# A change to a kernel

A Trainium2 kernel in raw Bass. Each change is traced through the code before it is run; then its result is given, and at the end why.

## The inputs

From the reference program:

~~~python
kernel_name = 'mk_conv_preact_d4_conv_nchw16_e4bbe3'
~~~

The reference program's inputs, by name, type and shape:

~~~text
x: float32 [16, 16, 256, 256]
L0_conv_weight: float32 [16, 16, 3, 3]
L1_conv_W1: float32 [4, 1, 3, 3]
L1_conv_b1: float32 [4]
L1_conv_Wred: float32 [1, 4, 1, 1]
L1_conv_bred: float32 [1]
L1_conv_Wspan: float32 [9, 1, 1, 1]
L1_conv_bspan: float32 [9]
L1_conv_W2: float32 [16, 64, 3, 3]
L1_conv_b2: float32 [16]
L1_conv_Weca: float32 [3]
L2_conv_w: float32 [16]
L2_conv_b: float32 [1]
~~~

## The kernel

This version passes the check below. Parts that the changes do not touch are left out, as marked.

~~~python
from contextlib import ExitStack
import concourse.bass as bass
from concourse import mybir
IMAGES, CHANNELS, SIDE = 16, 16, 256
FEATURES = 4
BLOCK = 8
BLOCKS = SIDE // BLOCK
HALF = BLOCKS // 2
PAD = SIDE + 2
PIXELS = SIDE * SIDE
PAIRS = BLOCKS // 2
P = 128
GROUPS = 4
ROW_N = CHANNELS * PAD
EULER = 2.718281828459045
XSLOTS = 2
WINDOW = 6
# ... lines 18 to 23 stand in the diff
def window_pairs(s):
    if s == 0:
# ... lines 26 to 35 left out
        for part in range(PARTS):
# ... lines 37 to 41 left out
PASSES, REST = pass_table()
def build(nc, x, consts, n_scr, out):
# ... lines 44 to 48 left out
    with ctx:
        def sb(name, shape):
            return ctx.enter_context(nc.sbuf_tensor(name, shape, f32))
        def sem(name):
            return ctx.enter_context(nc.semaphore(name))
        xt = sb("xt", [P, XSLOTS * BLOCKS, PAD])
        rt = sb("rt", [P, 4, 2, GROUPS * PAD])
        hs = sb("hs", [P, 2 * BLOCK * PAD])
        near_t = sb("near_t", [P, RING_T, PAD])
        near_b = sb("near_b", [P, RING_B + 2, PAD])
        ft = sb("ft", [P, GROUPS, 2, PAD])
        fb = sb("fb", [P, GROUPS, 2, SIDE])
        ti = sb("ti", [P, GROUPS, 2, SIDE])
# ... lines 62 to 71 stand in the diff
        wq = sb("wq", [P, 32])
        wab = sb("wab", [P, 2, 2, 3, 32])
        w2 = sb("w2", [P, 2, TAPS, 32])
        wl = sb("wl", [P, P])
        wls = sb("wls", [P, P])
        avg = sb("avg", [P, 5, P])
        ident = sb("ident", [P, P])
        bcol = sb("bcol", [P, 6])
        zero = sb("zero", [P, 129])
        expo = sb("expo", [P, 2])
        bnx, bn1, bn3 = (sb(n, [P, PAIRS, 6]) for n in ("bnx", "bn1", "bn3"))
        mvh, gsh, tvh = sb("mvh", [P, 2]), sb("gsh", [P, 4]), sb("tvh", [P, 4])
        mvt, gst, tvt = sb("mvt", [P, 2]), sb("gst", [P, 4]), sb("tvt", [P, 4])
        rs = [sb(f"rs{k}", [P, 2]) for k in range(4)]
        nb0 = sb("nb0", [P, 1])
        sv_new, sv = sb("sv_new", [P, 4]), sb("sv", [P, 4])
# ... lines 88 to 92 left out
        gate = sb("gate", [P, 1])
        ad = sb("ad", [P, 2])
        ab = sb("ab", [P, 2])
# ... lines 96 to 100 left out
        lim = sb("lim", [P, 4])
        inv = sb("inv", [P, 1])
        binv = sb("binv", [P, 1])
# ... lines 104 to 118 stand in the diff
        x_stats, x1_stats, x3_stats = sem("x_stats"), sem("x1_stats"), sem("x3_stats")
        stat_ready, group_ready, var_ready, rstd_ready = (
            [sem(f"{n}_{k}") for k in range(4)] for n in ("stat_ready", "group_ready", "var_ready", "rstd_ready"))
# ... lines 122 to 129 stand in the diff
        nt_loaded = [sem("near_t_even_loaded"), sem("near_t_odd_loaded")]
        nb_loaded = [sem("near_b_even_loaded"), sem("near_b_odd_loaded")]
        c_summed, c_used = sem("c_summed"), sem("c_used")
        pool_ready, logit_ready, glog_ready, gexp_ready = sem("pool_ready"), sem("logit_ready"), sem("glog_ready"), sem("gexp_ready")
        wl_ready, bias2_ready = sem("wl_ready"), sem("bias2_ready")
# ... lines 135 to 146 stand in the diff
        def windows(d):
            return range(2 * d, min(2 * d + 2, WINDOWS))
        def landed(bottom, t):
# ... lines 150 to 155 left out
        def loaded(t):
            return 16 * R_DMAS * sum(len(windows(v % STEPS)) for v in range(t % 2, t + 1, 2))
        def blocks(img, b, n):
            at = (img % XSLOTS) * BLOCKS + b
# ... lines 160 to 170 stand in the diff
            loads = [(w0[:, :, :], consts["w0"]), (w1[:, :, :], consts["w1"]), (wq[:, :], consts["wq"]),
                     (wab[:, :, :, :, :], consts["wab"]), (w2[:, :, :, :], consts["w2"]),
                     (wl[:, :], consts["wl"]), (avg[:, :, :], consts["avg"]), (ident[:, :], consts["ident"]),
                     (bcol[:, :], consts["bcol"])]
# ... lines 175 to 186 stand in the diff
                for dx in range(3):
                    up, down = 32 * dx, 32 * dx + 16
                    last, first, cols = xt[112:128, :, :], xt[0:16, :, :], slice(dx, dx + SIDE)
# ... lines 190 to 193 left out
                    for at, b, rows, src, n_blocks in parts:
                        sp.dma_start(halo[half][at:at + 16, b:b + n_blocks, :],
                                     rows[:, src:src + n_blocks, cols]).then_inc(halo_loaded[half], 16)
            def near_top(i, d):
                t = i * STEPS + d
                sp.wait_ge(ti_made, t + 1)
                for s in windows(d):
# ... lines 201 to 235 stand in the diff
            for row in (0, SIDE + 1):
                sp.dma_start(n_scr[row, :].rearrange("(p w) -> p w", w=129), zero[0:ROW_N // 129, :]).then_inc(borders_in, 16)
# ... lines 238 to 244 stand in the diff
            fills = [(zero[:, :], 0.0), (expo[:, :], -0.5), (euler[:, :], EULER), (ft[:, :, :, :], 0.0),
                     (near_t[:, :, :], 0.0), (near_b[:, :, :], 0.0)]
# ... lines 247 to 250 left out
            def rstd(img, k, src):
                pool.wait_ge(var_ready[k], img + 1)
                nc.gpsimd.tensor_tensor(rs[k][:, :], src[:, 2:4], expo[:, :], ALU.pow).then_inc(rstd_ready[k], 1)
# ... lines 254 to 266 stand in the diff
                for s in windows(d):
                    for slot, pair in window_pairs(s):
                        need(pool, c_summed, i * UNITS + ((pair - RING_B) // 4 + 1 if pair >= RING_B else 0))
# ... lines 270 to 302 stand in the diff
            pe.wait_ge(const_made, MADE)
            def group_stats(img, k, small, mv, mats):
                pe.wait_ge(stat_ready[k], img + 1)
                for m, mat in enumerate(mats):
                    last = nc.tensor.matmul(small[:, 2 * m:2 * m + 2], avg[:, mat, :], mv[:, :], start=True, stop=True)
# ... lines 308 to 315 stand in the diff
                kind = 0 if half == 0 else n == 1 and 2 or 1
                for g in range(GROUPS):
                    for a in range(2):
                        row = 32 * (2 * turn + a)
                        last = nc.tensor.matmul(psum[32 * g:32 * g + 32, a, 0:SIDE * n], w1[row:row + 30, kind, :],
# ... lines 321 to 378 left out
            def head_groups(n):
                if n is not None:
                    group_stats(n, 0, small_h, mvh, (0, 1))
            def head_bias(n):
                if n is not None:
                    pe.wait_ge(w0_ready, (n + 1) * 4)
                    for k in range(3):
                        nc.tensor.matmul(small_h[:, 8:9], w0s[:, k, :], gsh[:, 0:1], start=(k == 0), stop=False)
                    nc.tensor.matmul(small_h[:, 8:9], w0s[0:96, 3, :], gsh[0:96, 2:3], start=False, stop=True).then_inc(bias0_ready, 1)
            def tail_logit(t):
                pe.wait_ge(ti_made, (t + 1) * STEPS)
                pe.wait_ge(pool_ready, t + 1)
                nc.tensor.matmul(small_t[:, 0:1], avg[:, 4, :], pooled[:, 0:1], start=True, stop=True).then_inc(logit_ready, 1)
# ... lines 392 to 425 stand in the diff
                    pe.wait_ge(halo_loaded[0], (n + 1) * HALO_DMAS * 16)
                if q == 1:
                    pe.wait_ge(nb0_ready, n + 1)
# ... lines 429 to 431 left out
                at = (n % XSLOTS) * BLOCKS + 2 * q
                for k in range(3):
                    nc.tensor.matmul(psum[:, q % 2, :], w0s[:, k, :], xt[:, at:at + 2, k:k + SIDE], start=(k == 0), stop=False)
                b = 2 * q % HALF
                nc.tensor.matmul(psum[:, q % 2, :], w0s[0:96, 3, :], halo[2 * q // HALF][:, b:b + 2, :],
# ... lines 437 to 448 stand in the diff
                    if t is not None:
# ... lines 450 to 454 left out
                        if q == 3:
# ... lines 456 to 479 stand in the diff
            act.wait_ge(const_made, MADE)
            nc.scalar.preload_act_table_set("mish")
            def top(i, d, turn):
# ... lines 483 to 506 left out
            def output(i, u):
                act.wait_ge(c_summed, i * UNITS + u + 1)
                nc.scalar.activation(psum[:, 2 + u % 2, :], psum[:, 2 + u % 2, :], ACT.Mish, bias=bcol[:, 2:3],
                                     accum_out=msum[:, u:u + 1]).then_inc(c_used, 1)
            def outputs(i, passes):
                for u, k in passes:
# ... lines 513 to 570 stand in the diff
            V.memset(tvh[:, :], 1.0)
            V.memset(tvt[:, :], 1.0)
# ... lines 573 to 575 left out
            HEAD, TAIL = 0, 1
            def link(side, ins):
                linked[side] += 1
                ins.then_inc(chain[side], 1)
                dve.wait_ge(chain[side], linked[side])
# ... lines 581 to 584 left out
            def aggregate(side, img, done, bn, dst):
                dve.wait_ge(done, (img + 1) * PAIRS)
                link(side, V.bn_aggr(dst, bn[:, :, :].rearrange("p a b -> p (a b)")))
            def group_rstd(side, img, k, sets):
                small, gs, tv = ((small_h, gsh, tvh), (small_t, gst, tvt))[side]
                dve.wait_ge(group_ready[k], img + 1)
                link(side, V.tensor_copy(gs[:, 0:2 * sets], small[:, 0:2 * sets]))
                for s in range(sets):
                    last = V.scalar_tensor_tensor(out=tv[:, s:s + 1], in0=gs[:, 2 * s:2 * s + 1], scalar=gs[:, 2 * s:2 * s + 1],
                                                  in1=gs[:, 2 * s + 1:2 * s + 2], op0=ALU.mult, op1=ALU.subtract)
                link(side, last)
                V.tensor_scalar(tv[:, 2:2 + sets], tv[:, 0:sets], -1.0, 1e-5, ALU.mult, ALU.add).then_inc(var_ready[k], 1)
                dve.wait_ge(rstd_ready[k], img + 1)
            def inverted(i, d, part):
# ... lines 599 to 603 left out
                if part == 0:
# ... lines 605 to 607 left out
                    V.tensor_tensor(dst, src, qt[:, :, 0:n, :], ALU.mult).then_inc(ab_mult, 1)
                else:
# ... lines 610 to 616 stand in the diff
                V.scalar_tensor_tensor(out=mvh[:, 1:2], in0=mvh[:, 0:1], scalar=mvh[:, 0:1], in1=mvh[:, 1:2],
                                       op0=ALU.mult, op1=ALU.add).then_inc(stat_ready[0], 1)
            def head_weights(n):
                group_rstd(HEAD, n, 0, 2)
                for k in range(3):
                    V.tensor_scalar(w0s[:, k, :], w0[:, k, :], rs[0][:, 0:1], None, ALU.mult).then_inc(w0_ready, 1)
                V.tensor_scalar(w0s[:, 3, :], w0[:, 3, :], rs[0][:, 1:2], None, ALU.mult).then_inc(w0_ready, 1)
            def head_bias(n):
                dve.wait_ge(bias0_ready, n + 1)
                V.tensor_scalar(nb0[:, :], small_h[:, 8:9], -1.0, None, ALU.mult).then_inc(nb0_ready, 1)
# ... lines 627 to 630 left out
            def tail_gate(t):
                dve.wait_ge(logit_ready, t + 1)
                V.tensor_scalar(glog[:, :], small_t[:, 0:1], -1.0 / PIXELS, None, ALU.mult).then_inc(glog_ready, 1)
                dve.wait_ge(gexp_ready, t + 1)
# ... lines 635 to 667 stand in the diff
                V.tensor_reduce(mnmx[:, 1, k:k + 1], psum[:, 2 + k % 2, :], AX.X, ALU.min).then_inc(z_used, 1)
            def limits(t):
                dve.wait_ge(z_used, (t + 1) * PAIRS * 2)
# ... lines 671 to 682 left out
                link(TAIL, V.scalar_tensor_tensor(out=lim[:, 2:4], in0=lim[:, 0:2], scalar=0.1, in1=lim[:, 0:2],
                                                  op0=ALU.mult, op1=ALU.max))
# ... lines 685 to 699 stand in the diff
                    if t is not None:
# ... lines 701 to 704 left out
                        if q == 4:
# ... lines 706 to 772 stand in the diff
    w0 = np.zeros((P, 4, P), np.float32)
# ... lines 774 to 795 left out
        at = 32 * g
# ... lines 797 to 830 left out
    avg = np.zeros((P, 5, P), np.float32)
    wl = np.zeros((P, P), np.float32)
# ... lines 833 to 867 left out
    n_scr = nc.dram_tensor("normalised", [SIDE + 2, ROW_N], f32, kind="Internal").ap()
# ... lines 869 to 872 left out
~~~

## The check

Each version is built for the chip and then run in the instruction-level simulator with its race detector on. The run must end, and the outputs must be finite and agree with the reference within bounds. A version can fail by a data race, a semaphore race, a deadlock, NaN or inf, wrong values, a read of memory that it has not written, or a refusal by the build. The simulator fills memory that was never written with NaN and refuses most reads of bytes that still belong to an earlier tile. The race detector takes semaphore waits and drains, with what follows from them, as order. Queue order serves between TensorE's matmuls and transposes, except in the row-tile case below; on another engine it does not order a compute instruction's write after an earlier compute instruction's read, whatever the distance. It also counts as data races, when nothing orders them, two engines on one PSUM bank and 32-partition quadrant, reads included; two matmuls from different row tiles of one tiling mode into one bank and quadrant; and two Pool instructions in which different Q7 cores both read or both write the same 16 partitions, the cores being counted from each operand's start partition. A wait on an engine's compute instruction covers its earlier compute instructions. Most reads of SBUF or PSUM bytes last written under another tensor's name are refused, padding included.

## Change 1, to the kernel above

~~~diff
--- before.py
+++ after.py
@@ -18,6 +18,12 @@
 WINDOWS = 21
 STEPS = (WINDOWS + 1) // 2
 PARTS = 4
+Y_SLOTS = 4
+X_SEMS = 8
+N_SLOTS = 4
+N_PARTS = 8
+OUT_STEPS = {4: (0, 1, 2), 5: (3, 4, 5), 6: (6, 7)}
+X_STEPS = {7: range(0, 6), 8: range(6, 11), 9: range(11, 16)}
 RING_T, RING_B = 16, 18
 UNITS = 16
 TAPS = 6
@@ -62,10 +68,9 @@
         qt = sb("qt", [P, GROUPS, 2, SIDE])
         halo = [hs[0:96, 0:HALF * SIDE].rearrange("p (b w) -> p b w", w=SIDE),
                 rt[0:96, :, :, :].rearrange("p a h w -> p (a h w)")[:, 0:HALF * SIDE].rearrange("p (b w) -> p b w", w=SIDE)]
-        n_stage = hs[:, :].rearrange("p (a b w) -> p a b w", a=2, w=PAD)
-        yt = ti[:, :, :, :].rearrange("p g a w -> p (g a w)").rearrange("p (k w) -> p k w", w=512)
+        n_stage = hs[:, :].rearrange("p (a b w) -> p a b w", a=N_SLOTS, w=PAD)
+        yt = sb("yt", [P, Y_SLOTS, 512])
         junk = [hs[:, SIDE * k:SIDE * (k + 1)] for k in range(16)]
-        junk += [t[:, g, a, :] for t in (qt, fb) for g in range(GROUPS) for a in range(2)]
         w0 = sb("w0", [P, 4, P])
         w0s = sb("w0s", [P, 4, P])
         w1 = sb("w1", [P, 3, 32])
@@ -104,15 +109,14 @@
         cst = sb("cst", [P, 1])
         vs = sb("vs", [P, SIDE])
         acc = sb("acc", [P, 2 * SIDE])
-        half_sum = sb("half_sum", [P, SIDE])
         dots = sb("dots", [P, BLOCKS])
         osc = sb("osc", [P, BLOCKS])
         obi = sb("obi", [P, BLOCKS])
         gm3 = sb("gm3", [P, 4])
         psum = ctx.enter_context(nc.psum_tensor("psum", [P, 8, 512], f32))
-        small_h, small_t = psum[:, 1, :], psum[:, 5, :]
+        small_h, small_t, small_y = psum[:, 1, :], psum[:, 5, :], psum[:, 3, 256:]
         consts_in, borders_in, const_made = sem("consts_in"), sem("borders_in"), sem("const_made")
-        x_loaded = [sem("x_even_loaded"), sem("x_odd_loaded")]
+        x_loaded = [sem(f"x_{k}_loaded") for k in range(X_SEMS)]
         x_wrapped = sem("x_wrapped")
         halo_loaded = [sem("halo_top_loaded"), sem("halo_bottom_loaded")]
         chain = [sem("chain_head"), sem("chain_tail")]
@@ -122,8 +126,8 @@
         w0_ready, bias0_ready, nb0_ready = sem("w0_ready"), sem("bias0_ready"), sem("nb0_ready")
         l0_summed, l0_used = sem("l0_summed"), sem("l0_used")
         n_coef, n_made = sem("n_coef"), sem("n_made")
-        n_stored = [sem("n_stored_even"), sem("n_stored_odd")]
-        r_loaded = [sem(f"r_{k}_loaded") for k in range(2)]
+        n_stored = [sem(f"n_{k}_stored") for k in range(N_SLOTS)]
+        r_loaded = [[sem(f"r_{h}_{k}_loaded") for k in range(2)] for h in ("top", "bottom")]
         f_summed, ft_made, fb_made = sem("f_summed"), sem("ft_made"), sem("fb_made")
         q_summed, q_made = sem("q_summed"), sem("q_made")
         ab_summed, ab_mult, ti_made = sem("ab_summed"), sem("ab_mult"), sem("ti_made")
@@ -135,12 +139,12 @@
         z_summed, z_used = sem("z_summed"), sem("z_used")
         ext_ready, ext_turned, ext_wide, lim_ready = sem("ext_ready"), sem("ext_turned"), sem("ext_wide"), sem("lim_ready")
         coef2_ready, y_summed, y_used, y_added = sem("coef2_ready"), sem("y_summed"), sem("y_used"), sem("y_added")
-        x2_made, leaky_made = sem("x2_made"), sem("leaky_made")
+        gate_ready, x2_made, leaky_made = sem("gate_ready"), sem("x2_made"), sem("leaky_made")
         acc_added, means_read, vs_made = sem("acc_added"), sem("means_read"), sem("vs_made")
         swap_summed, coef3_ready, out_stored = sem("swap_summed"), sem("coef3_ready"), sem("out_stored")
         out_made = [sem("out_top_made"), sem("out_bottom_made")]
         MADE = 6
-        HALO_DMAS, OUT_DMAS, R_DMAS = 9, 8, 8
+        HALO_DMAS, OUT_DMAS, R_DMAS = 9, 8, 4
         def need(eng, on, value):
             if value > 0:
                 eng.wait_ge(on, value)
@@ -160,11 +164,16 @@
             return xt[:, at:at + n, 1:SIDE + 1]
         def following(i):
             return i + 1 if i + 1 < IMAGES else None
-        def phases(phase_a, phase_b):
-            phase_b(None, 0)
+        def before(i):
+            return i - 1 if i > 0 else None
+        def phases(features, middle, late):
+            middle(None, 0)
             for i in range(IMAGES):
-                phase_a(i, following(i))
-                phase_b(i, following(i))
+                features(before(i), i, following(i))
+                middle(i, following(i))
+            late(IMAGES - 1)
+        def y_pairs(d, part):
+            return range(8 * d + 2 * part, 8 * d + 2 * part + 2) if d < 2 else ()
         block = ctx.enter_context(nc.Block())
         @block.sync
         def _(sp):
@@ -175,12 +184,12 @@
             for dst, src in loads:
                 sp.dma_start(dst, src).then_inc(consts_in, 16)
             def load_x(n, k):
-                need(sp, x_loaded[k % 2], (n * (PAIRS // 2) + k // 2) * 32)
+                need(sp, x_loaded[k % X_SEMS], (n * (PAIRS // X_SEMS) + k // X_SEMS) * 32)
                 for b in (2 * k, 2 * k + 1):
                     src = x[n:n + 1, :, b * BLOCK:(b + 1) * BLOCK, :]
                     sp.dma_start(xt[:, (n % XSLOTS) * BLOCKS + b, 1:SIDE + 1],
                                  bass.AP(src.tensor, src.offset, [[SIDE, BLOCK], [PIXELS, CHANNELS], [1, SIDE]])
-                                 ).then_inc(x_loaded[k % 2], 16)
+                                 ).then_inc(x_loaded[k % X_SEMS], 16)
             def load_halo(n, half):
                 b0 = (n % XSLOTS) * BLOCKS + half * HALF
                 wrap = (n % XSLOTS) * BLOCKS + (1 - half) * (BLOCKS - 1)
@@ -201,35 +210,38 @@
                     for slot, pair in window_pairs(s):
                         need(sp, c_summed, i * UNITS + ((pair - RING_T) // 4 + 1 if pair >= RING_T else 0))
                         sp.dma_start(near_t[:, pair % RING_T, 1:SIDE + 1], ti[slot::4, :, s % 2, :]).then_inc(nt_loaded[t % 2], 16)
-            def phase_a(i, n):
+            def store_out(t, rows):
+                for half in range(2):
+                    sp.wait_ge(out_made[half], (t + 1) * HALF)
+                for r in rows:
+                    at = (t % XSLOTS) * BLOCKS
+                    sp.dma_start(out[t:t + 1, :, r:SIDE:BLOCK, :].rearrange("a c b w -> (a c) b w"),
+                                 xt[16 * r:16 * r + 16, at:at + BLOCKS, 1:SIDE + 1]).then_inc(out_stored, 16)
+            def features(t, i, n):
                 for d in range(STEPS + 1):
-                    if n is not None and d == 0:
-                        need(sp, out_stored, i * OUT_DMAS * 16)
-                    if n is not None and d < PAIRS // 2:
-                        load_x(n, 2 * d)
-                        load_x(n, 2 * d + 1)
                     if d > 0:
                         near_top(i, d - 1)
-                    if n is not None and d == PAIRS // 2 + 1:
+                    if t is not None and d in OUT_STEPS:
+                        store_out(t, OUT_STEPS[d])
+                    if n is not None and d in X_STEPS:
+                        need(sp, out_stored, i * OUT_DMAS * 16)
+                        for k in X_STEPS[d]:
+                            load_x(n, k)
+                    if n is not None and d == STEPS:
                         sp.wait_ge(x_wrapped, (n + 1) * 2)
                         load_halo(n, 0)
                 if n is not None:
                     sp.wait_ge(f_summed, (i + 1) * STEPS * 4)
                     load_halo(n, 1)
-            def phase_b(t, n):
-                if n is not None:
-                    for k in range(4):
-                        sp.wait_ge(n_made, n * 6 + (2, 4, 5, 6)[k])
-                        sp.dma_start(n_scr[8 * BLOCK * k + 1:8 * BLOCK * (k + 1) + 1, :]
+            def middle(t, n):
+                if n is not None:
+                    for k in range(N_PARTS):
+                        sp.wait_ge(n_made, n * (N_PARTS + N_SLOTS) + (2 * k + 2 if k < N_SLOTS else N_SLOTS + k + 1))
+                        sp.dma_start(n_scr[4 * BLOCK * k + 1:4 * BLOCK * (k + 1) + 1, :]
                                      .rearrange("(b r) (c w) -> (r c) b w", r=BLOCK, c=CHANNELS),
-                                     n_stage[:, k % 2, 0:8, :]).then_inc(n_stored[k % 2], 16)
-                if t is not None:
-                    for half in range(2):
-                        sp.wait_ge(out_made[half], (t + 1) * HALF)
-                    for r in range(BLOCK):
-                        at = (t % XSLOTS) * BLOCKS
-                        sp.dma_start(out[t:t + 1, :, r:SIDE:BLOCK, :].rearrange("a c b w -> (a c) b w"),
-                                     xt[16 * r:16 * r + 16, at:at + BLOCKS, 1:SIDE + 1]).then_inc(out_stored, 16)
+                                     n_stage[:, k % N_SLOTS, :, :]).then_inc(n_stored[k % N_SLOTS], 16)
+            def late(t):
+                store_out(t, range(OUT_DMAS))
             for k in range(PAIRS):
                 load_x(0, k)
             sp.wait_ge(const_made, MADE)
@@ -238,7 +250,7 @@
             sp.wait_ge(x_wrapped, 2)
             load_halo(0, 0)
             load_halo(0, 1)
-            phases(phase_a, phase_b)
+            phases(features, middle, late)
             sp.wait_ge(out_stored, IMAGES * OUT_DMAS * 16)
         @block.gpsimd
         def _(pool):
@@ -254,13 +266,13 @@
             def load_r(i, d):
                 t = i * STEPS + d
                 need(pool, f_summed, 4 * (t - 1))
-                for s in windows(d):
-                    for half in range(2):
+                for half in (1, 0):
+                    for s in windows(d):
                         for g in range(GROUPS):
                             src = n_scr[half * (SIDE // 2) + WINDOW * s:half * (SIDE // 2) + WINDOW * s + 10, g * GROUPS * PAD:]
                             pool.dma_start(rt[32 * g:32 * g + 30, 2 * (t % 2) + s % 2, half, 0:GROUPS * PAD - 2],
                                            bass.AP(src.tensor, src.offset, [[ROW_N, 10], [1, 3], [1, GROUPS * PAD - 2]])
-                                           ).then_inc(r_loaded[t % 2], 16)
+                                           ).then_inc(r_loaded[half][t % 2], 16)
             def near_bottom(i, d):
                 t = i * STEPS + d
                 pool.wait_ge(fb_made, 2 * t + 2)
@@ -270,33 +282,41 @@
                         kept = {0: [RING_B], 1: [1, RING_B + 1]}.get(pair, [pair % RING_B])
                         for at in kept:
                             pool.dma_start(near_b[:, at, 1:SIDE + 1], fb[slot::4, :, s % 2, :]).then_inc(nb_loaded[t % 2], 16)
-            def phase_a(i, n):
-                for half in range(2):
-                    pool.wait_ge(n_stored[half], (i + 1) * 32)
+            def add_up(t, k):
+                if k == 0:
+                    nc.gpsimd.memset(acc[:, :], 0.0).then_inc(acc_added, 1)
+                pool.wait_ge(acc_added, t * (PAIRS + 1) + k + 1)
+                pool.wait_ge(y_added, t * PAIRS + k + 1)
+                nc.gpsimd.tensor_tensor(acc[:, :].rearrange("p (b w) -> p b w", w=SIDE), acc[:, :].rearrange("p (b w) -> p b w", w=SIDE),
+                                        blocks(t, 2 * k, 2), ALU.add).then_inc(acc_added, 1)
+            def features(t, i, n):
+                for k in range(N_SLOTS):
+                    pool.wait_ge(n_stored[k], (i + 1) * 16 * N_PARTS // N_SLOTS)
                 load_r(i, 0)
                 for d in range(STEPS):
                     if d + 1 < STEPS:
                         load_r(i, d + 1)
+                    if t is not None and d < 3:
+                        for k in (range(0, 6), range(6, 13), range(13, 16))[d]:
+                            add_up(t, k)
+                        if d == 2:
+                            rstd(t, 3, tvt)
                     near_bottom(i, d)
                 if n is not None:
                     rstd(n, 0, tvh)
-            def phase_b(t, n):
+            def middle(t, n):
                 if t is not None:
                     pool.wait_ge(glog_ready, t + 1)
                     nc.gpsimd.tensor_tensor(gexp[:, :], euler[:, :], glog[:, :], ALU.pow).then_inc(gexp_ready, 1)
                     rstd(t, 2, tvt)
                 if n is not None:
                     rstd(n, 1, tvh)
-                if t is not None:
-                    nc.gpsimd.memset(acc[:, :], 0.0).then_inc(acc_added, 1)
-                    for k in range(PAIRS):
-                        pool.wait_ge(acc_added, t * (PAIRS + 1) + k + 1)
-                        pool.wait_ge(y_added, t * PAIRS + k + 1)
-                        nc.gpsimd.tensor_tensor(acc[:, :].rearrange("p (b w) -> p b w", w=SIDE), acc[:, :].rearrange("p (b w) -> p b w", w=SIDE),
-                                                blocks(t, 2 * k, 2), ALU.add).then_inc(acc_added, 1)
-                    rstd(t, 3, tvt)
+            def late(t):
+                for k in range(PAIRS):
+                    add_up(t, k)
+                rstd(t, 3, tvt)
             rstd(0, 0, tvh)
-            phases(phase_a, phase_b)
+            phases(features, middle, late)
         @block.tensor
         def _(pe):
             pe.wait_ge(consts_in, 144)
@@ -308,8 +328,8 @@
                 last.then_inc(group_ready[k], 1)
             def conv1(i, d, half, turn):
                 t = i * STEPS + d
-                if half == 1 and turn == 0:
-                    pe.wait_ge(r_loaded[t % 2], loaded(t))
+                if turn == 0:
+                    pe.wait_ge(r_loaded[half][t % 2], loaded(t))
                 need(pe, ft_made, 2 * t + (turn if half == 0 else 0))
                 need(pe, fb_made, 2 * t + (2 if half == 0 else turn))
                 n = len(windows(d))
@@ -392,34 +412,49 @@
             def tail_bias(t):
                 pe.wait_ge(wl_ready, (t + 1) * 2)
                 nc.tensor.matmul(small_t[:, 4:5], wl[:, :], ab[:, 1:2], start=True, stop=True).then_inc(bias2_ready, 1)
-            def second(i, d, part):
+            def second(t, i, d, part):
+                if t is not None:
+                    for k in y_pairs(d, part):
+                        layer2(t, k, 1)
+                    if d == 2 and part == 0:
+                        pe.wait_ge(y_used, (t + 1) * PAIRS)
+                    if d == 2 and part == 1:
+                        groups_y(t)
+                    if d == 2 and part == 2:
+                        swap(t)
+                    if d == 3 and part == 0:
+                        pe.wait_ge(vs_made, t + 1)
                 for u, k in PASSES[d, part]:
                     conv2(i, u, k)
-            def phase_a(i, n):
-                if i > 0:
-                    pe.wait_ge(vs_made, i)
-                    pe.wait_ge(y_used, i * PAIRS)
+            def groups_y(t):
+                group_stats(t, 3, small_y, mvt, (0, 2))
+            def swap(t):
+                pe.wait_ge(means_read, t + 1)
+                pe.wait_ge(acc_added, (t + 1) * (PAIRS + 1))
+                nc.tensor.matmul(psum[:, 3, 0:SIDE], avg[:, 3, :], acc[:, 0:SIDE], start=True, stop=False)
+                nc.tensor.matmul(psum[:, 3, 0:SIDE], avg[:, 3, :], acc[:, SIDE:2 * SIDE], start=False, stop=True).then_inc(swap_summed, 1)
+            def features(t, i, n):
+                if t is not None:
+                    pe.wait_ge(coef2_ready, t + 1)
                 for d in range(STEPS + 1):
                     if d > 0:
                         spans(i, d - 1, 0)
                     if d < STEPS:
                         conv1(i, d, 1, 0)
-                    second(i, d, 0)
+                    second(t, i, d, 0)
                     if d < STEPS:
                         conv1(i, d, 1, 1)
-                    second(i, d, 1)
+                    second(t, i, d, 1)
                     if d > 0:
                         spans(i, d - 1, 1)
                     if d < STEPS:
                         conv1(i, d, 0, 0)
-                    second(i, d, 2)
+                    second(t, i, d, 2)
                     if d < STEPS:
                         reduce(i, d)
                         conv1(i, d, 0, 1)
-                    second(i, d, 3)
-                    if d == STEPS - 1:
-                        pe.wait_ge(ft_made, (i + 1) * STEPS * 2)
-                        head_groups(n)
+                    second(t, i, d, 3)
+                head_groups(n)
                 head_bias(n)
             def layer0(n, q):
                 if q == 0:
@@ -437,12 +472,13 @@
                                  start=False, stop=True).then_inc(l0_summed, 1)
             def layer2(t, k, again):
                 if not again:
+                    pe.wait_ge(x2_made, t * PAIRS + k + 1)
                     need(pe, z_used, (t * PAIRS + k - 1) * 2)
                 else:
                     need(pe, y_used, t * PAIRS + k - 1)
                 nc.tensor.matmul(psum[:, 2 + k % 2, :], wls[:, :], blocks(t, 2 * k, 2),
                                  start=True, stop=True).then_inc((z_summed, y_summed)[again], 1)
-            def phase_b(t, n):
+            def middle(t, n):
                 for q in range(PAIRS):
                     if n is not None:
                         layer0(n, q)
@@ -456,24 +492,29 @@
                             group_stats(t, 2, small_t, mvt, (0,))
                         if q == 5:
                             tail_bias(t)
-                        if 6 <= q < 14:
-                            layer2(t, 2 * (q - 6), 0)
-                            layer2(t, 2 * (q - 6) + 1, 0)
+                        if q >= 6:
+                            layer2(t, q - 6, 0)
+                if t is not None:
+                    layer2(t, 10, 0)
+                    layer2(t, 11, 0)
                 if n is not None:
                     group_stats(n, 1, small_h, mvh, (0,))
                 if t is not None:
+                    for k in range(12, PAIRS):
+                        layer2(t, k, 0)
                     pe.wait_ge(ext_ready, t + 1)
                     nc.tensor.transpose(small_t[0:2, 8:8 + P], ext[:, :], ident[:, :]).then_inc(ext_turned, 1)
                     pe.wait_ge(ext_wide, t + 1)
                     nc.tensor.matmul(small_t[:, 0:2], ext_r[:, :], ident[0:2, 0:2], start=True, stop=True).then_inc(lim_ready, 1)
-                    for k in range(PAIRS):
-                        layer2(t, k, 1)
-                    group_stats(t, 3, small_t, mvt, (0, 2))
-                    pe.wait_ge(acc_added, (t + 1) * (PAIRS + 1))
-                    nc.tensor.matmul(psum[:, 6, :], avg[:, 3, :], acc[:, :], start=True, stop=True).then_inc(swap_summed, 1)
+            def late(t):
+                for k in range(PAIRS):
+                    layer2(t, k, 1)
+                pe.wait_ge(y_used, (t + 1) * PAIRS)
+                groups_y(t)
+                swap(t)
             head_groups(0)
             head_bias(0)
-            phases(phase_a, phase_b)
+            phases(features, middle, late)
         @block.scalar
         def _(act):
             act.wait_ge(consts_in, 144)
@@ -513,58 +554,71 @@
                     if k == TAPS - 1:
                         output(i, u)
             def wrap(n):
-                for u in range(2):
-                    act.wait_ge(x_loaded[u], (n + 1) * (PAIRS // 2) * 32)
+                for u in range(X_SEMS):
+                    act.wait_ge(x_loaded[u], (n + 1) * (PAIRS // X_SEMS) * 32)
                 at = (n % XSLOTS) * BLOCKS
                 b = slice(at, at + BLOCKS)
                 nc.scalar.activation(xt[:, b, 0:1], xt[:, b, SIDE:SIDE + 1], ACT.Copy).then_inc(x_wrapped, 1)
                 nc.scalar.activation(xt[:, b, SIDE + 1:SIDE + 2], xt[:, b, 1:2], ACT.Copy).then_inc(x_wrapped, 1)
-            def phase_a(i, n):
+            def y_evicted(t, k):
+                if k == 0:
+                    act.wait_ge(coef2_ready, t + 1)
+                act.wait_ge(y_summed, t * PAIRS + k + 1)
+                need(act, y_added, t * PAIRS + k + 1 - Y_SLOTS)
+                nc.scalar.activation(yt[:, k % Y_SLOTS, :], psum[:, 2 + k % 2, :],
+                                     ACT.Identity, scale=inv[:, :], bias=binv[:, :]).then_inc(y_used, 1)
+            def out_half(t):
+                act.wait_ge(coef3_ready, t + 1)
+                for b in range(HALF, BLOCKS):
+                    nc.scalar.activation(blocks(t, b, 1), blocks(t, b, 1), ACT.Identity,
+                                         scale=osc[:, b:b + 1], bias=obi[:, b:b + 1]).then_inc(out_made[1], 1)
+            def second(t, i, d, part):
+                if t is not None:
+                    for k in y_pairs(d, part):
+                        y_evicted(t, k)
+                    if d == 4 and part == 0:
+                        out_half(t)
+                outputs(i, PASSES[d, part])
+            def features(t, i, n):
                 for d in range(STEPS + 1):
                     if d < STEPS:
                         bottom(i, d, 0)
-                    outputs(i, PASSES[d, 0])
+                    second(t, i, d, 0)
                     if d < STEPS:
                         bottom(i, d, 1)
-                    outputs(i, PASSES[d, 1])
+                    second(t, i, d, 1)
                     if d < STEPS:
                         top(i, d, 0)
-                    outputs(i, PASSES[d, 2])
+                    second(t, i, d, 2)
                     if d < STEPS:
                         reduced(i, d)
                         top(i, d, 1)
-                    outputs(i, PASSES[d, 3])
-                    if n is not None and d == PAIRS // 2 + 1:
+                    second(t, i, d, 3)
+                    if n is not None and d == STEPS - 1:
                         wrap(n)
-            def phase_b(t, n):
+            def middle(t, n):
                 if t is not None:
                     outputs(t, REST)
+                    act.wait_ge(gate_ready, t + 1)
+                    for k in range(PAIRS):
+                        nc.scalar.activation(blocks(t, 2 * k, 2), blocks(t, 2 * k, 2),
+                                             ACT.Identity, scale=ad[:, 0:1], bias=ad[:, 1:2]).then_inc(x2_made, 1)
                 if n is not None:
                     act.wait_ge(n_coef, n + 1)
-                    for k in range(4):
-                        if k >= 2:
-                            act.wait_ge(n_stored[k % 2], n * 32 + 16)
+                    for k in range(N_PARTS):
+                        if k >= N_SLOTS:
+                            act.wait_ge(n_stored[k % N_SLOTS], (n * (N_PARTS // N_SLOTS) + k // N_SLOTS) * 16)
                         else:
-                            nc.scalar.activation(n_stage[:, k, 0:8, 0:PAD:PAD - 1], zero[:, 0:16].rearrange("p (b w) -> p b w", w=2),
+                            nc.scalar.activation(n_stage[:, k, :, 0:PAD:PAD - 1], zero[:, 0:8].rearrange("p (b w) -> p b w", w=2),
                                                  ACT.Copy).then_inc(n_made, 1)
-                        nc.scalar.activation(n_stage[:, k % 2, 0:8, 1:SIDE + 1], blocks(n, 8 * k, 8),
+                        nc.scalar.activation(n_stage[:, k % N_SLOTS, :, 1:SIDE + 1], blocks(n, 4 * k, 4),
                                              ACT.Identity, scale=sv_new[:, 2:3], bias=sv_new[:, 3:4]).then_inc(n_made, 1)
-                if t is not None:
-                    act.wait_ge(coef2_ready, t + 1)
-                    for k in range(PAIRS):
-                        act.wait_ge(y_summed, t * PAIRS + k + 1)
-                        if k >= 4:
-                            act.wait_ge(y_added, t * PAIRS + k - 3)
-                        nc.scalar.activation(yt[:, k % 4, :], psum[:, 2 + k % 2, :],
-                                             ACT.Identity, scale=inv[:, :], bias=binv[:, :]).then_inc(y_used, 1)
-                        nc.scalar.activation(blocks(t, 2 * k, 2), blocks(t, 2 * k, 2),
-                                             ACT.Identity, scale=ad[:, 0:1], bias=cst[:, :]).then_inc(x2_made, 1)
-                    act.wait_ge(coef3_ready, t + 1)
-                    for b in range(HALF, BLOCKS):
-                        nc.scalar.activation(blocks(t, b, 1), blocks(t, b, 1), ACT.Identity,
-                                             scale=osc[:, b:b + 1], bias=obi[:, b:b + 1]).then_inc(out_made[1], 1)
+            def late(t):
+                for k in range(PAIRS):
+                    y_evicted(t, k)
+                out_half(t)
             wrap(0)
-            phases(phase_a, phase_b)
+            phases(features, middle, late)
         @block.vector
         def _(dve):
             V = nc.vector
@@ -610,7 +664,7 @@
                     dve.wait_ge(ab_mult, t + 1)
                     V.tensor_tensor(dst, src, dst, ALU.add).then_inc(ti_made, 1)
             def x_moments(n, k):
-                dve.wait_ge(x_loaded[k % 2], (n * (PAIRS // 2) + k // 2 + 1) * 32)
+                dve.wait_ge(x_loaded[k % X_SEMS], (n * (PAIRS // X_SEMS) + k // X_SEMS + 1) * 32)
                 V.bn_stats(bnx[:, k, :], blocks(n, 2 * k, 2)).then_inc(x_stats, 1)
             def head_moments(n):
                 aggregate(HEAD, n, x_stats, bnx, mvh[:, :])
@@ -635,33 +689,19 @@
                 link(TAIL, V.tensor_scalar(gate[:, :], gexp[:, :], 1.0, None, ALU.add))
                 link(TAIL, V.reciprocal(gate[:, :], gate[:, :]))
                 V.tensor_scalar(ad[:, 0:1], gate[:, :], sv[:, 2:3], 1.0, ALU.mult, ALU.add)
-                link(TAIL, V.tensor_scalar(ad[:, 1:2], gate[:, :], sv[:, 3:4], None, ALU.mult))
+                V.tensor_scalar(ad[:, 1:2], gate[:, :], sv[:, 3:4], None, ALU.mult).then_inc(gate_ready, 1)
+                dve.wait_ge(gate_ready, t + 1)
                 V.tensor_scalar(mvt[:, 0:1], sv[:, 0:1], ad[:, 0:1], ad[:, 1:2], ALU.mult, ALU.add)
                 link(TAIL, V.tensor_scalar(mvt[:, 1:2], sv[:, 1:2], ad[:, 0:1], ad[:, 0:1], ALU.mult, ALU.mult))
                 V.scalar_tensor_tensor(out=mvt[:, 1:2], in0=mvt[:, 0:1], scalar=mvt[:, 0:1], in1=mvt[:, 1:2],
                                        op0=ALU.mult, op1=ALU.add).then_inc(stat_ready[2], 1)
             def tail_weights(t):
                 group_rstd(TAIL, t, 2, 1)
-                link(TAIL, V.tensor_scalar(ab[:, 0:1], rs[2][:, 0:1], ad[:, 0:1], None, ALU.mult))
-                V.tensor_scalar(ab[:, 1:2], ad[:, 1:2], gst[:, 0:1], rs[2][:, 0:1], ALU.subtract, ALU.mult).then_inc(wl_ready, 1)
-                V.tensor_scalar(wls[:, :], wl[:, :], ab[:, 0:1], None, ALU.mult).then_inc(wl_ready, 1)
+                V.tensor_scalar(ab[:, 1:2], gst[:, 0:1], -1.0, rs[2][:, 0:1], ALU.mult, ALU.mult).then_inc(wl_ready, 1)
+                V.tensor_scalar(wls[:, :], wl[:, :], rs[2][:, 0:1], None, ALU.mult).then_inc(wl_ready, 1)
             def tail_bias(t):
                 dve.wait_ge(bias2_ready, t + 1)
                 link(TAIL, V.tensor_scalar(nb2[:, :], small_t[:, 4:5], bcol[:, 1:2], None, ALU.add))
-            def phase_a(i, n):
-                for d in range(STEPS + 1):
-                    for part in range(2):
-                        if d > 0:
-                            inverted(i, d - 1, part)
-                        if n is not None and 1 <= d <= PAIRS // 2:
-                            x_moments(n, 2 * (d - 1) + part)
-                    if n is not None:
-                        if d == PAIRS // 2 + 1:
-                            head_moments(n)
-                        if d == STEPS - 1:
-                            head_weights(n)
-                if n is not None:
-                    head_bias(n)
             def z_extremes(t, k):
                 dve.wait_ge(z_summed, t * PAIRS + k + 1)
                 V.tensor_reduce(mnmx[:, 0, k:k + 1], psum[:, 2 + k % 2, :], AX.X, ALU.max).then_inc(z_used, 1)
@@ -685,15 +725,100 @@
                 link(TAIL, V.tensor_scalar(inv[:, :], lim[:, 2:3], lim[:, 3:4], 1e-8, ALU.subtract, ALU.add))
                 link(TAIL, V.reciprocal(inv[:, :], inv[:, :]))
                 V.tensor_scalar(binv[:, :], nb2[:, :], inv[:, :], None, ALU.mult)
-                link(TAIL, V.tensor_scalar(cst[:, :], lim[:, 3:4], inv[:, :], -1.0, ALU.mult, ALU.mult))
-                V.tensor_scalar(cst[:, :], cst[:, :], ad[:, 1:2], None, ALU.add).then_inc(coef2_ready, 1)
-            def phase_b(t, n):
+                V.tensor_scalar(cst[:, :], lim[:, 3:4], inv[:, :], -1.0, ALU.mult, ALU.mult).then_inc(coef2_ready, 1)
+            def y_added_up(t, k):
+                if k == 0:
+                    dve.wait_ge(coef2_ready, t + 1)
+                if k < PAIRS:
+                    dve.wait_ge(y_used, t * PAIRS + k + 1)
+                    y = yt[:, k % Y_SLOTS, :]
+                    V.scalar_tensor_tensor(out=y, in0=y, scalar=0.1, in1=y, op0=ALU.mult, op1=ALU.max).then_inc(leaky_made, 1)
+                if k > 0:
+                    dve.wait_ge(y_added, t * PAIRS + k)
+                    V.bn_stats(bn3[:, k - 1, :], blocks(t, 2 * (k - 1), 2)).then_inc(x3_stats, 1)
+                if k < PAIRS:
+                    dve.wait_ge(leaky_made, t * PAIRS + k + 1)
+                    V.scalar_tensor_tensor(out=blocks(t, 2 * k, 2), in0=y.rearrange("p (b w) -> p b w", w=SIDE), scalar=cst[:, :],
+                                           in1=blocks(t, 2 * k, 2), op0=ALU.add, op1=ALU.add).then_inc(y_added, 1)
+            def y_moments(t):
+                aggregate(TAIL, t, x3_stats, bn3, mvt[:, :])
+                V.scalar_tensor_tensor(out=mvt[:, 1:2], in0=mvt[:, 0:1], scalar=mvt[:, 0:1], in1=mvt[:, 1:2],
+                                       op0=ALU.mult, op1=ALU.add).then_inc(stat_ready[3], 1)
+            def y_groups(t):
+                dve.wait_ge(group_ready[3], t + 1)
+                link(TAIL, V.tensor_copy(gst[:, 0:4], small_y[:, 0:4]))
+                link(TAIL, V.scalar_tensor_tensor(out=tvt[:, 0:1], in0=gst[:, 0:1], scalar=gst[:, 0:1],
+                                                  in1=gst[:, 1:2], op0=ALU.mult, op1=ALU.subtract))
+                V.tensor_scalar(tvt[:, 2:3], tvt[:, 0:1], -1.0, 1e-5, ALU.mult, ALU.add).then_inc(var_ready[3], 1)
+                V.tensor_scalar(gm3[:, 0:1], gst[:, 0:1], -1.0, None, ALU.mult)
+                V.tensor_scalar(gm3[:, 1:2], gst[:, 2:3], -float(SIDE), None, ALU.mult).then_inc(means_read, 1)
+                dve.wait_ge(means_read, t + 1)
+            def y_sums(t):
+                dve.wait_ge(rstd_ready[3], t + 1)
+                link(TAIL, V.tensor_scalar(gm3[:, 2:3], gm3[:, 0:1], rs[3][:, 0:1], None, ALU.mult))
+                dve.wait_ge(swap_summed, t + 1)
+                V.tensor_scalar(vs[:, :], psum[:, 3, 0:SIDE], gm3[:, 1:2], None, ALU.add).then_inc(vs_made, 1)
+                dve.wait_ge(vs_made, t + 1)
+            def y_dots(t, half):
+                for b in range(HALF):
+                    at = HALF * half + b
+                    last = V.scalar_tensor_tensor(out=junk[b].rearrange("p (b w) -> p b w", b=1), in0=blocks(t, at, 1), scalar=gm3[:, 0:1],
+                                                  in1=vs[:, :].rearrange("p (b w) -> p b w", b=1), op0=ALU.add, op1=ALU.mult,
+                                                  accum_out=dots[:, at:at + 1])
+                link(TAIL, last)
+            def y_gates(t):
+                link(TAIL, V.tensor_scalar(dots[:, :], dots[:, :], 0.0, None, ALU.is_gt))
+                V.tensor_scalar(osc[:, :], dots[:, :], rs[3][:, 0:1], 1.0, ALU.mult, ALU.add)
+                V.tensor_scalar(obi[:, :], dots[:, :], gm3[:, 2:3], None, ALU.mult).then_inc(coef3_ready, 1)
+                dve.wait_ge(coef3_ready, t + 1)
+            def out_half(t):
+                for b in range(HALF):
+                    V.tensor_scalar(blocks(t, b, 1), blocks(t, b, 1), osc[:, b:b + 1], obi[:, b:b + 1],
+                                    ALU.mult, ALU.add).then_inc(out_made[0], 1)
+            def features(t, i, n):
+                for d in range(STEPS + 1):
+                    if d > 0:
+                        inverted(i, d - 1, 0)
+                    if t is not None:
+                        for part in range(2):
+                            for k in y_pairs(d, part):
+                                y_added_up(t, k)
+                        if d == 2:
+                            y_added_up(t, PAIRS)
+                            y_moments(t)
+                            y_groups(t)
+                        if d == 3:
+                            if i is not None:
+                                for k in range(N_SLOTS):
+                                    dve.wait_ge(n_stored[k], (i + 1) * 16 * N_PARTS // N_SLOTS)
+                            y_dots(t, 0)
+                    if d > 0:
+                        inverted(i, d - 1, 1)
+                    if t is not None:
+                        for part in range(2, 4):
+                            for k in y_pairs(d, part):
+                                y_added_up(t, k)
+                        if d == 2:
+                            y_sums(t)
+                        if d == 3:
+                            y_dots(t, 1)
+                            y_gates(t)
+                            out_half(t)
+                    if n is not None:
+                        for k in X_STEPS.get(d - 1, ()):
+                            x_moments(n, k)
+                        if d == STEPS - 1:
+                            head_moments(n)
+                if n is not None:
+                    head_weights(n)
+                    head_bias(n)
+            def middle(t, n):
                 for q in range(PAIRS):
                     if n is not None:
                         dve.wait_ge(l0_summed, n * PAIRS + q + 1)
                         if q == 0:
+                            dve.wait_ge(nb0_ready, n + 1)
                             dve.wait_ge(halo_loaded[1], (n + 1) * HALO_DMAS * 16)
-                            dve.wait_ge(nb0_ready, n + 1)
                         V.scalar_tensor_tensor(out=blocks(n, 2 * q, 2), in0=psum[:, q % 2, :].rearrange("p (b w) -> p b w", w=SIDE),
                                                scalar=nb0[:, :], in1=blocks(n, 2 * q, 2),
                                                op0=ALU.add, op1=ALU.add).then_inc(l0_used, 1)
@@ -706,67 +831,42 @@
                             tail_weights(t)
                         if q == 5:
                             tail_bias(t)
-                        if 6 <= q < 14:
-                            z_extremes(t, 2 * (q - 6))
-                            z_extremes(t, 2 * (q - 6) + 1)
+                        if q >= 6:
+                            z_extremes(t, q - 6)
                     if n is not None:
                         dve.wait_ge(l0_used, n * PAIRS + q + 1)
                         V.bn_stats(bn1[:, q, :], blocks(n, 2 * q, 2)).then_inc(x1_stats, 1)
                 if n is not None:
                     aggregate(HEAD, n, x1_stats, bn1, sv_new[:, 0:2])
                     second_moment(1, sv_new, mvh)
+                if t is not None:
+                    z_extremes(t, 10)
+                    z_extremes(t, 11)
+                if n is not None:
                     group_rstd(HEAD, n, 1, 1)
                     V.tensor_copy(sv_new[:, 2:3], rs[1][:, 0:1])
                     V.scalar_tensor_tensor(out=sv_new[:, 3:4], in0=gsh[:, 0:1], scalar=-1.0, in1=rs[1][:, 0:1],
                                            op0=ALU.mult, op1=ALU.mult).then_inc(n_coef, 1)
                 if t is not None:
+                    for k in range(12, PAIRS):
+                        z_extremes(t, k)
                     limits(t)
-                    for k in range(PAIRS + 1):
-                        if k < PAIRS:
-                            dve.wait_ge(y_used, t * PAIRS + k + 1)
-                            y = yt[:, k % 4, :]
-                            V.scalar_tensor_tensor(out=y, in0=y, scalar=0.1, in1=y, op0=ALU.mult, op1=ALU.max).then_inc(leaky_made, 1)
-                        if k > 0:
-                            dve.wait_ge(y_added, t * PAIRS + k)
-                            V.bn_stats(bn3[:, k - 1, :], blocks(t, 2 * (k - 1), 2)).then_inc(x3_stats, 1)
-                        if k < PAIRS:
-                            dve.wait_ge(x2_made, t * PAIRS + k + 1)
-                            dve.wait_ge(leaky_made, t * PAIRS + k + 1)
-                            V.tensor_tensor(blocks(t, 2 * k, 2), blocks(t, 2 * k, 2),
-                                            y.rearrange("p (b w) -> p b w", w=SIDE), ALU.add).then_inc(y_added, 1)
-                    aggregate(TAIL, t, x3_stats, bn3, mvt[:, :])
-                    V.scalar_tensor_tensor(out=mvt[:, 1:2], in0=mvt[:, 0:1], scalar=mvt[:, 0:1], in1=mvt[:, 1:2],
-                                           op0=ALU.mult, op1=ALU.add).then_inc(stat_ready[3], 1)
-                    group_rstd(TAIL, t, 3, 1)
-                    V.tensor_scalar(gm3[:, 0:1], gst[:, 0:1], -1.0, None, ALU.mult)
-                    link(TAIL, V.tensor_scalar(gm3[:, 1:2], small_t[:, 2:3], -float(SIDE), None, ALU.mult))
-                    V.tensor_scalar(gm3[:, 2:3], gm3[:, 0:1], rs[3][:, 0:1], None, ALU.mult).then_inc(means_read, 1)
-                    dve.wait_ge(swap_summed, t + 1)
-                    link(TAIL, V.tensor_copy(half_sum[:, :], psum[:, 6, 0:SIDE]))
-                    V.scalar_tensor_tensor(out=vs[:, :], in0=psum[:, 6, SIDE:2 * SIDE], scalar=gm3[:, 1:2], in1=half_sum[:, :],
-                                           op0=ALU.add, op1=ALU.add).then_inc(vs_made, 1)
-                    dve.wait_ge(vs_made, t + 1)
-                    if n is not None:
-                        for half in range(2):
-                            dve.wait_ge(n_stored[half], (n + 1) * 32)
-                    for b in range(BLOCKS):
-                        last = V.scalar_tensor_tensor(out=junk[b].rearrange("p (b w) -> p b w", b=1), in0=blocks(t, b, 1), scalar=gm3[:, 0:1],
-                                                      in1=vs[:, :].rearrange("p (b w) -> p b w", b=1), op0=ALU.add, op1=ALU.mult,
-                                                      accum_out=dots[:, b:b + 1])
-                    link(TAIL, last)
-                    link(TAIL, V.tensor_scalar(dots[:, :], dots[:, :], 0.0, None, ALU.is_gt))
-                    V.tensor_scalar(osc[:, :], dots[:, :], rs[3][:, 0:1], 1.0, ALU.mult, ALU.add)
-                    V.tensor_scalar(obi[:, :], dots[:, :], gm3[:, 2:3], None, ALU.mult).then_inc(coef3_ready, 1)
-                    dve.wait_ge(coef3_ready, t + 1)
-                    for b in range(HALF):
-                        V.tensor_scalar(blocks(t, b, 1), blocks(t, b, 1), osc[:, b:b + 1], obi[:, b:b + 1],
-                                        ALU.mult, ALU.add).then_inc(out_made[0], 1)
+            def late(t):
+                for k in range(PAIRS + 1):
+                    y_added_up(t, k)
+                y_moments(t)
+                y_groups(t)
+                y_sums(t)
+                y_dots(t, 0)
+                y_dots(t, 1)
+                y_gates(t)
+                out_half(t)
             for k in range(PAIRS):
                 x_moments(0, k)
             head_moments(0)
             head_weights(0)
             head_bias(0)
-            phases(phase_a, phase_b)
+            phases(features, middle, late)
 def _weights(L0, W1, b1, Wred, bred, Wspan, bspan, W2, b2, Weca, w, b):
     import numpy as np
     c = {}
~~~

### Trace

1. Hunks in order.
- Constants: Y_SLOTS, X_SEMS, N_SLOTS, N_PARTS, OUT_STEPS, X_STEPS.
- `n_stage` becomes 4 slots over `hs`; `yt` becomes its own tensor; the `qt`/`fb` junk rows go, and so does `half_sum`.
- `small_y` lies in PSUM bank 3, columns 256 up. Eight `x_loaded`, four `n_stored` and 2x2 `r_loaded` semaphores; `gate_ready` is new; R_DMAS is 4.
- `phases` becomes features(before, i, following), middle, late.
- SP: output stores move into feature steps, and x loads to later ones. Pool: `add_up` moves there. PE: second `layer2`, `groups_y` and `swap` move there. ACT: x2 is formed early in middle; y eviction and `out_half` sit in features. DVE follows, with `cst` added later and `wls` built from rs[2] alone.

2. Space. xt 66048, rt 33024, hs 16512, near_t 16512, near_b 20640, ft 8256, and fb, ti, qt 24576 give 185568. w0/w0s 4096, w1/wq/wab/w2 3584, wl/wls 1024, avg/ident 3072 give 197344. bcol/zero/expo 548, bn 1152, vs/acc 3072, dots/osc/obi 384 give 202500. yt 8192 gives 210692. The usable size is about 208 KiB, leaving about 2,100. The remaining printed tensors are columns of up to 16 bytes. Lines 88-92 and 96-100 are left out; a 512-byte ext_r and small columns should fit, but the total is not fully closed. The semaphore increase is about eleven, and the count appears below the 256 on the core, of which some are reserved.

3. n_stage. 4·4·258 = 4128 words, exactly `hs`. n_made: k=0 gives 2, k=3 gives 8, k=4 needs 9 (`N_SLOTS + k + 1`), k=7 needs 12, the image total. Is slot 0 free at k=4? ACT waits on n_stored[0] >= (2n+1)·16. Borders persist from k-4. Rows 32k+1 to 32k+32 cover 256. Pool's 32(i+1) per slot matches two stores.

4. Junk and halo in `hs`. `y_dots(t,0)` waits on all n_stored[k] for image i. It writes 16 rows of 256, then links; half 1 reuses them after that link. `load_halo(n,0)` comes at d=11. SP has already waited on out_made at d=4, which follows the dots. For i=0 there is no such wait, but near_top's ti_made follows r_loaded, which follows Pool's n_stored waits. Ordered.

5. r_loaded. Each half receives 4 DMAs per window, so `loaded(t)` with R_DMAS=4 fits: t=0 needs 128. PE waits at turn 0 of each half. Load t+2 waits on f_summed 4(t+1), after all of conv1(t), so a later increment cannot satisfy the earlier wait. halo[1] over `rt` waits on the image's full f_summed, and PE has waited on both halves by then.

6. x loads. k=0 and k=8 share semaphore 0; load 8 waits on (2n+1)·32 and moments use the same arithmetic. `wrap` waits on (n+1)·64. Slot reuse waits on out_stored i·128; rows 0-2, 3-5, 6-7 make eight stores. `load_x` for n=1 uses the unused slot 1 and needs none.

7. Middle. ACT waits on gate_ready, then writes x2; `ad` is complete because the increment's instruction covers the earlier one. Does layer2 overwrite an unfinished bank 2 or 3 from REST? It waits on x2_made, and those ACT instructions follow `outputs(t, REST)`; the wait covers them. z schedule: layer2(0) at q=6, layer2(9) at q=15, then 10, which needs z 8 used, and 11, which needs z 9. DVE gives stat_ready[1] before z 10, so PE's group_stats is served; pair 12 needs z 10. No cycle.

8. Arithmetic. Normalising x2 gives weight rs and bias -mean·rs, matching `ab[:,1:2]`. The final value is leaky + x2 + cst, where ad1 already lies in x2. The same sum as before results. Swap sums both halves by accumulation: start True, then start False, in one region.

9. y pipeline. At d=0 k=0..7, at d=1 k=8..15. yt slot k%4 is free at y_added t·16+k-3, which is `k + 1 - Y_SLOTS`. PE's k=2 waits on y_used t·16+1, so bank 2 is read. PE enters after coef2_ready, so the extreme reads are over. In `late` that wait is missing, but ext_ready follows limits' z_used wait. DVE's write of pair k follows y_used, which follows the matmul reading that pair.

10. Bank 3. At d=2 part 0 PE waits on all y_used; groups_y writes column 256 up. `swap` clears the bank's bits only after means_read, once gst is copied. d=3 part 0 waits on vs_made. PASSES is left out: a conv2 of an odd unit at d=2, or any at d<2, would collide. Window counting suggests seven pairs after step 0, enough for unit 0 only, which is bank 2. Nothing printed contradicts the layout.

11. Deadlock around d=2. Pool adds 0-5, 6-12, 13-15. Before near_bottom(i,0) it needs y_added 6, from d=0. Before near_bottom(i,1) it needs 13, made in DVE d=1 after inverted(i,0,1), whose spans precede PE part 2. rstd(3) needs var_ready[3], from y_groups, from PE part 1 of d=2; rt for step 2 was loaded in Pool's d=1. Then PE's swap has acc_added 17(t+1) and means_read before DVE's y_sums. Coef3 comes at d=3, ACT's half at d=4, SP's stores after it. No cycle appears.

12. acc. The memset of k=0 against PE's earlier swap read: Pool has waited on n_stored(i), which follows n_coef on DVE, which follows the earlier swap_summed. add_up waits on its own acc_added. DVE's `out_half` overwrite of blocks follows swap_summed and hence every Pool read; ACT's half follows coef3_ready.

13. Removed wait: `pe.wait_ge(ft_made, (i + 1) * STEPS * 2)` before head_groups. conv1 uses banks 0 and 1, and small_h is bank 1, so ACT's top(i,10,1) must have read it. head_groups now follows spans(i,10,·) at d=11. `ft` is the padded buffer, single-buffered; spans with three taps presumably reads it and so must wait on ft_made. Those lines are left out; the stat_ready[0] wait alone would not order it. No printed line shows a violation.

14. Remaining places. rs[3], tvt and gst are separated by means_read and rstd_ready. cst is read after `dve.wait_ge(coef2_ready, t + 1)`. PE's head_groups needs head_moments, issued at DVE d=10, before head_weights; SP has issued all x loads by d=9. No operand breaks an engine rule; Pool touches only SBUF.

15. Weighing. No certain fault is found. The open risks are bank 1 at head_groups, conv2's pass placement against bank 3, and SBUF within about 2 KiB. The riskiest new access is `small_y`/swap in bank 3, closed by the y_used wait at d=2 and the vs_made wait at d=3. The forecast is that the version passes.

Verdict before the run: it passes the check (chance of passing: 75 in 100).

### Result

The version passed the check. It also gave the right result on a Trainium2 chip.

## Why change 1 passed

A near version failed with a data race:

~~~text
RaceCondition: Single-core race (core 0)
READ(nb0) without proper synchronization with prior op WRITE(nb0) which is DVE instruction #29, but this READ is only synchronized with DVE instructions through #28.
Prior Instruction I-53760 : DVE TensorScalarPtr wait:S[bias0_ready]>=1 out=[dt.float32@nb0_set:[[1, 128], [1, 1]]] in=[dt.float32@psum_set+520:[[4096, 128], [1, 1]], -1] op0=AluOpType.mult reverse0=False op1=AluOpType.bypass reverse1=False apply_transpose=False is_tensor_scalar_addr=False is_scalar_tensor_tensor=False is_tensor_tensor_scan=False negate_second_output=False  update:S[nb0_ready]++1
[cut]
~~~

From that version to this one:

~~~diff
--- before.py
+++ after.py
@@ -818,4 +818,5 @@
                         dve.wait_ge(l0_summed, n * PAIRS + q + 1)
                         if q == 0:
+                            dve.wait_ge(nb0_ready, n + 1)
                             dve.wait_ge(halo_loaded[1], (n + 1) * HALO_DMAS * 16)
                         V.scalar_tensor_tensor(out=blocks(n, 2 * q, 2), in0=psum[:, q % 2, :].rearrange("p (b w) -> p b w", w=SIDE),
~~~

The place that broke in the near version is the hand-over of `nb0` on the Vector engine. `head_bias` writes it with `V.tensor_scalar(nb0[:, :], small_h[:, 8:9], -1.0, ...)`, and the first update in `middle` reads it as `scalar=nb0[:, :]`.

At q = 0 nothing else orders the pair. `l0_summed` comes from TensorE, and PE waits on `nb0_ready` only `if q == 1:`. `halo_loaded[1]` counts DMA completions, which at the start do not depend on that write. The changed kernel keeps `dve.wait_ge(nb0_ready, n + 1)`, now before the halo wait. The order of the two waits does not matter, since both precede the read.

The near version lacks exactly that line. Its message names the pair: `READ(nb0)` against `WRITE(nb0)`, DVE instruction #29, with the reader synchronized only through #28. The printed prior instruction updates `nb0_ready`, the semaphore whose wait was restored.

The deciding rule is in the Trainium skill's VectorE page: the DRAIN between two ops does not make a same-engine read after write safe. The message applies it to two DVE instructions, so queue order did not count as synchronization. The page measured stale `[P,1]` scalar operands between adjacent ops. Whether the near version would read stale bytes on a chip, with the other waits between, is not shown here.

The trace in hindsight. The forecast was right. Steps 9 and 10 decided it, following `y_used`, `means_read` and `vs_made` across the reused PSUM banks, yet no step traced `nb0`: the wait that the near version lacked was never examined.

Recounts agree: 210692 bytes with about 2,100 left, 4128 words in `hs`, `n_made` 9 and 12, 128 for t = 0, `out_stored` i·128, y_added 6 and 13.

Step 2's space total, step 10's placement of `conv2` ("Window counting suggests") and step 13's reader of `ft` ("presumably") rested on left-out lines. The result settles that the build has room and that the detector found no conflict in bank 3 or bank 1.

To carry over. When waits before a Vector instruction are moved or regrouped, check each `[P, 1]` scalar operand for a completion wait on its own producer, even when the same engine wrote it. With no drain between, a wait on another engine covers it only if that engine had waited, directly or through a chain of waits, for the write or for later compute of the engine that wrote it.
